# A change to a kernel

A Trainium2 kernel in raw Bass. Each change is traced through the code before it is run; then its result is given, and at the end why.

## The inputs

From the reference program:

~~~python
kernel_name = 'mk_conv_seq_d4_conv_nchw512_r2_d4b286'
~~~

The reference program's inputs, by name, type and shape:

~~~text
x: float32 [1, 256, 32, 32]
L0_conv_w_qkv: float32 [384, 256]
L0_conv_w_proj: float32 [256, 128]
L0_conv_b_proj: float32 [256]
L0_conv_pos_bias: float32 [1, 8, 16, 16]
L0_conv_gamma: float32 [256]
L0_conv_beta: float32 [256]
L1_conv_gn_gamma: float32 [256]
L1_conv_gn_beta: float32 [256]
L1_conv_wq: float32 [256, 256]
L1_conv_bq: float32 [256]
L1_conv_wk: float32 [256, 256]
L1_conv_bk: float32 [256]
L1_conv_wv: float32 [256, 256]
L1_conv_bv: float32 [256]
L1_conv_wo: float32 [256, 256]
L1_conv_bo: float32 [256]
L2_conv_gamma: float32 [256]
L2_conv_beta: float32 [256]
L2_conv_w_qkv: float32 [768, 256]
L2_conv_b_qkv: float32 [768]
L2_conv_w_proj: float32 [256, 256]
L2_conv_b_proj: float32 [256]
L3_conv_Wq: float32 [128, 256]
L3_conv_bq: float32 [128]
L3_conv_Wk: float32 [128, 256]
L3_conv_bk: float32 [128]
L3_conv_Wv: float32 [256, 256]
L3_conv_bv: float32 [256]
L3_conv_Ws: float32 [32, 256]
L3_conv_bs: float32 [32]
L3_conv_We: float32 [32, 256]
L3_conv_be: float32 [32]
~~~

## The kernel

This version passes the check below. Parts that the changes do not touch are left out, as marked.

~~~python
from contextlib import ExitStack
import concourse.bass as bass
from concourse import mybir
F32 = mybir.dt.float32
F32R = mybir.dt.float32r
ALU = mybir.AluOpType
ACT = mybir.ActivationFunctionType
AX = mybir.AxisListType
P = 128
C = 256
KC = C // P
N = 1024
HALF = 512
NH = 8
TILES = N // P
DP = 32
LEAD = 12
LAG = 2
STEPS = NH * TILES
E_BUFS = 4
LAYERS = 3
HEAD_DIM = (16, 32, 32)
POS_ROWS = 4
SPLIT_ROWS = tuple(3 * d + (POS_ROWS if d == 16 else 0) for d in HEAD_DIM)
SHIFT_ROWS = tuple(n + 2 for n in SPLIT_ROWS)
RING = 3
REC_PARTS = 8
NORM_GROUP = 8
EPS_LN = 1e-5
EPS_GN = (None, 1e5, 1e-5)
L3_COLS = 128 + 128 + 256 + 32
L3_DIM = 32
RES = 16
W_COLS = (3 * 128 + C, 4 * C, 4 * C)
def attention_chain(nc, x, w0, w1, w2, w3, pos_bias, cols, row3, out):
    ctx = ExitStack()
    with ctx:
        def sb(name, shape, dt=F32):
            return ctx.enter_context(nc.sbuf_tensor(name, shape, dt))
        def sem(name):
            return ctx.enter_context(nc.semaphore(name))
        X = sb("X", [P, KC, N])
        XN = sb("XN", [P, KC, N])
        q_full = sb("q_full", [P, 4, HALF])
        qH = sb("qH", [P, 2, N], F32R)
        qL = sb("qL", [P, 2, N], F32R)
        kH = sb("kH", [P, 2, N], F32R)
# ... lines 48 to 50 left out
        V = sb("V", [P, TILES, NH * DP])
        E = sb("E", [P, E_BUFS, N])
        ones = sb("ones", [P, P])
# ... lines 54 to 57 left out
        W = [sb(f"W{l}", [P, KC, W_COLS[l]]) for l in range(LAYERS)]
        W3 = sb("W3", [P, KC, L3_COLS + L3_DIM])
        col = sb("col", [P, 40])
# ... lines 61 to 72 left out
        qbias = sb("qbias", [P, 2])
# ... lines 74 to 90 left out
        QK3 = V[:, :, P:2 * P]
        S = ctx.enter_context(nc.psum_tensor("S", [P, 2 * RING, HALF], F32))
        B = S[:, 0:RING, :]
        A = S[:, RING:2 * RING, :]
        PV = ctx.enter_context(nc.psum_tensor("PV", [P, HALF], F32))
        M = ctx.enter_context(nc.psum_tensor("M", [P, HALF], F32))
        B_PROJ, GAM, BET = [(0, 1), (12, 13), (24, 25)], [(2, 3), (14, 15), (26, 27)], [(4, 5), (16, 17), (28, 29)]
        BQ, BK, BV = [None, (6, 7), (18, 19)], [None, (8, 9), (20, 21)], [None, (10, 11), (22, 23)]
        BE = 30
        x_in, cols_in, w_in, pos_dma, row_in, out_dma = (sem("x_in"), sem("cols_in"), [sem(f"w_in{l}") for l in range(4)],
                                                         sem("pos_dma"), sem("row_in"), sem("out_dma"))
        const_set, v_zero = sem("const_set"), sem("v_zero")
        pool_chain, dve_chain, act_chain = sem("pool_chain"), sem("dve_chain"), sem("act_chain")
        pos_ready, pos_rows = sem("pos_ready"), sem("pos_rows")
        xn_ready = sem("xn_ready")
        qbias_set = sem("qbias_set")
        proj_done, proj_used = sem("proj_done"), sem("proj_used")
        full_ready = sem("full_ready")
        split_ready = sem("split_ready")
        stack_dma = [sem(f"stack_dma{h}") for h in range(NH)]
        a_done, a_used = sem("a_done"), sem("a_used")
        negmax_ready, rows_done, rows_used = sem("negmax_ready"), sem("rows_done"), sem("rows_used")
        shift_dma = [sem(f"shift_dma{i}") for i in range(2)]
        b_done, e_ready, pv_done, pv_used = sem("b_done"), sem("e_ready"), sem("pv_done"), sem("pv_used")
        rec_ready, att_ready, att_tail = sem("rec_ready"), sem("att_ready"), sem("att_tail")
        out_done, x_ready = sem("out_done"), sem("x_ready")
        stats_in, stat_ready, stat_done = sem("stats_in"), sem("stat_ready"), sem("stat_done")
# ... lines 118 to 123 left out
            sem("ke_done"), sem("ke_used"), sem("vo_done"), sem("fin_ready"))
        UNITS = [[("q", 0, 0), ("q", 0, 1), ("k", 0, 0), ("k", 0, 1), ("v", 0, 4), ("v", 4, 4)]]
        for _ in range(2):
            UNITS.append([("q", 0, 0), ("q", 0, 1), ("k", 0, 0), ("k", 0, 1)] + [("v", t, 2) for t in (0, 2, 4, 6)]
                         + [("q", 1, 0), ("q", 1, 1), ("k", 1, 0), ("k", 1, 1)])
        UNIT0 = [sum(len(u) for u in UNITS[:l]) for l in range(LAYERS)]
        QK0 = [sum(sum(x[0] != "v" for x in u) for u in UNITS[:l]) for l in range(LAYERS)]
        def qk_index(l, n):
            return QK0[l] + sum(x[0] != "v" for x in UNITS[l][:n])
        LATE = [{}, {0: 8, 2: 9, 4: 10, 6: 11}, {0: 8, 2: 9, 4: 10, 6: 11}]
        STACK_DMAS = 6
        def stack_count(l):
            return 16 * STACK_DMAS * (l + 1)
        REC_LAYER = 3 * REC_PARTS + 3
        def rec_count(l, h):
            return l * REC_LAYER + (REC_PARTS * (h // 2 + 1) if h < 6 else 3 * REC_PARTS + (1 if h == 6 else 3))
        UNIT_ORDER = (0, 2, 1, 3)
        QUARTER = HALF // 2
        block = ctx.enter_context(nc.Block())
        def head_source(l, h):
            return (0, 16 * h) if l == 0 else (h // 4, DP * (h % 4))
        def load_stack(eng, l, h):
            c, p = head_source(l, h)
            rows = HEAD_DIM[l]
            for dst, src, blk in ((q_stack, qH, 0), (k_stack, kH, 0), (q_stack, qH, 1), (k_stack, kL, 1),
                                  (q_stack, qL, 2), (k_stack, kH, 2)):
                eng.dma_start(dst[rows * blk:rows * (blk + 1), h, :].bitcast(F32),
                              src[p:p + rows, c, :].bitcast(F32)).then_inc(stack_dma[h], 16)
        @block.sync
        def _(sp):
            for c in range(KC):
                sp.dma_start(X[:, c, :], x[c]).then_inc(x_in, 16)
                if c == 0:
                    sp.dma_start(W[0][:, :, :], w0).then_inc(w_in[0], 16)
            sp.dma_start(W[1][:, :, :], w1).then_inc(w_in[1], 16)
            sp.dma_start(W[2][:, :, :], w2).then_inc(w_in[2], 16)
            sp.dma_start(W3[:, :, :], w3).then_inc(w_in[3], 16)
            sp.dma_start(bias3[:, :], row3.to_broadcast([P, L3_COLS])).then_inc(row_in, 16)
            sp.wait_ge(pos_ready, 3)
            p0 = SPLIT_ROWS[0] - POS_ROWS
            highs, lows = posH[:, :].bitcast(F32), posL[:, :].bitcast(F32)
            for dst, r, src in ((q_stack, p0, highs), (q_stack, p0 + 1, lows), (k_stack, p0 + 2, highs),
                                (k_stack, p0 + 3, lows), (k_stack, p0, one_rows), (k_stack, p0 + 1, one_rows),
                                (q_stack, p0 + 2, one_rows), (q_stack, p0 + 3, one_rows),
                                (k_stack, p0 + 4, one_rows), (k_stack, p0 + 5, one_rows),
                                (k_stack, SPLIT_ROWS[1], one_rows), (k_stack, SPLIT_ROWS[1] + 1, one_rows)):
                sp.dma_start(dst[r:r + 1, :, :].bitcast(F32), src).then_inc(pos_rows, 16)
            def shift_rows(l, h):
                n = l * NH + h
                sp.wait_ge(rows_used, 2 * (n + 1))
                for r, src in ((0, mH), (1, mL)):
                    sp.dma_start(q_stack[SPLIT_ROWS[l] + r:SPLIT_ROWS[l] + r + 1, h, :].bitcast(F32)
                                 .rearrange("o (t c) -> o t c", t=TILES),
                                 src[:, n % 2, :].bitcast(F32)).then_inc(shift_dma[n % 2], 16)
            for l in range(LAYERS):
                sp.wait_ge(split_ready, QK0[l] + 4)
                if l:
                    sp.wait_ge(b_done, 2 * STEPS * l)
                for h in range(2):
                    load_stack(sp, l, h)
                for h in range(NH):
                    if h + 2 == 4 and l:
                        sp.wait_ge(split_ready, QK0[l] + 8)
                    if h + 2 < NH:
                        load_stack(sp, l, h + 2)
                    shift_rows(l, h)
            for n in range(4):
                sp.wait_ge(fin_ready, n + 1)
                sp.dma_start(out[n // 2, :, HALF * (n % 2):HALF * (n % 2 + 1)],
                             XN[:, n // 2, HALF * (n % 2):HALF * (n % 2 + 1)]).then_inc(out_dma, 16)
            sp.wait_ge(out_dma, 64)
        @block.gpsimd
        def _(pool):
            pool.memset(ident[:, :], 0.0).then_inc(pool_chain, 1)
            pool.memset(group_avg[:, :], 1.0 / NORM_GROUP).then_inc(pool_chain, 1)
            pool.memset(chan_avg[:, :], 1.0 / C).then_inc(const_set, 1)
            pool.memset(ones[:, :], 1.0).then_inc(const_set, 1)
            pool.memset(one_rows[:, :], 1.0).then_inc(pos_ready, 1)
            pool.memset(eps[:, 0:1], EPS_LN).then_inc(const_set, 1)
            pool.memset(eps[:, 1:2], EPS_GN[1]).then_inc(const_set, 1)
            pool.memset(eps[:, 2:3], EPS_GN[2]).then_inc(const_set, 1)
            pool.wait_ge(pool_chain, 2)
            pool.affine_select(out=ident[:, :], in_=ident[:, :], compare_op=ALU.not_equal, fill=1.0, base=0,
                               pattern=[[-1, P]], channel_multiplier=1).then_inc(const_set, 1)
            ga = group_avg[:, :].rearrange("p (g j) -> p g j", j=NORM_GROUP)
            pool.affine_select(out=ga, in_=ga, compare_op=ALU.is_ge, fill=0.0, base=0,
                               pattern=[[-NORM_GROUP, P // NORM_GROUP], [0, NORM_GROUP]],
                               channel_multiplier=1).then_inc(pool_chain, 1)
            pool.wait_ge(pool_chain, 3)
            pool.affine_select(out=ga, in_=ga, compare_op=ALU.is_ge, fill=0.0, base=NORM_GROUP - 1,
                               pattern=[[NORM_GROUP, P // NORM_GROUP], [0, NORM_GROUP]],
                               channel_multiplier=-1).then_inc(const_set, 1)
            pool.memset(V[:, :, :], 0.0).then_inc(v_zero, 1)
            for l in range(LAYERS):
                for h in range(NH):
                    n = l * NH + h
                    r = 64 * (h % 2)
                    last = h == NH - 1
                    if last:
                        pool.wait_ge(rec_ready, rec_count(l, h) - 1)
                    else:
                        pool.wait_ge(rec_ready, rec_count(l, h))
                    if h == 0 and l:
                        pool.wait_ge(out_done, 4 * l)
                    wide = QUARTER if last else HALF
                    for half in range(2):
                        src = slice(r + DP * half, r + DP * half + DP)
                        pool.tensor_tensor(att[DP * (h % 4):DP * (h % 4) + DP, h // 4, HALF * half:HALF * half + wide],
                                           pv_sb[src, h // 2 % 2, 0:wide], rec_sb[src, 0:wide], ALU.mult).then_inc(att_ready, 1)
        @block.scalar
        def _(act):
            act.dma_start(col[:, :], cols).then_inc(cols_in, 16)
            act.dma_start(pos_in[:, :, :], pos_bias[0]).then_inc(pos_dma, 16)
            chain = [0]
            def link(ins):
                chain[0] += 1
                ins.then_inc(act_chain, 1)
                act.wait_ge(act_chain, chain[0])
            def project_out(l, n):
                kind, c, half = UNITS[l][n]
                u = UNIT0[l] + n
                act.wait_ge(proj_done, u + 1)
                if kind == "v":
                    t, tiles = c, half
                    if l == 0:
                        act.activation(V[:, t:t + tiles, :].rearrange("p t (h d) -> p t h d", d=DP)[:, :, :, 0:16],
                                       B[:, u % RING, :].rearrange("p (t h d) -> p t h d", t=tiles, d=16),
                                       ACT.Copy).then_inc(proj_used, 1)
                    else:
                        act.activation(V[:, t:t + tiles, :], B[:, u % RING, :].rearrange("p (t d) -> p t d", t=tiles),
                                       ACT.Copy).then_inc(proj_used, 1)
                    return
                i = qk_index(l, n)
                high = (qH if kind == "q" else kH)[:, c, HALF * half:HALF * (half + 1)]
                scale = float(HEAD_DIM[l]) ** -0.5 if kind == "q" else 1.0
                bias = 0.0
                if l:
                    bias = qbias[:, c:c + 1] if kind == "q" else col[:, BK[l][c]:BK[l][c] + 1]
                if i >= 4:
                    act.wait_ge(split_ready, i - 3)
                act.activation(q_full[:, i % 4, :], B[:, u % RING, :], ACT.Identity, bias=bias,
                               scale=scale).then_inc(full_ready, 1)
                act.activation(high, B[:, u % RING, :], ACT.Identity, bias=bias, scale=scale).then_inc(proj_used, 1)
            def probabilities(l, s):
                g = l * STEPS + s
                if g >= E_BUFS:
                    act.wait_ge(pv_done, g + 1 - E_BUFS)
                for half in range(2):
                    v = 2 * g + half
                    act.wait_ge(b_done, v + 1)
                    act.activation(E[:, g % E_BUFS, HALF * half:HALF * (half + 1)], B[:, v % RING, :],
                                   ACT.Exp).then_inc(e_ready, 1)
            def pv_out(l, h):
                n = l * NH + h
                r = 64 * (h % 2)
                act.wait_ge(pv_done, TILES * (n + 1))
                if n >= 4:
                    before = (l, h - 4) if h >= 4 else (l - 1, h + NH - 4)
                    act.wait_ge(rec_ready, rec_count(*before))
                    act.wait_ge(att_ready, 2 * (n - 3))
                if l and h == 3:
                    act.wait_ge(att_tail, 2 * l)
                slot = h // 2 % 2
                act.activation(den_sb[r:r + 64, slot, :], PV[64:128, :], ACT.Copy).then_inc(pv_used, 1)
                act.activation(pv_sb[r:r + 64, slot, :], PV[0:64, :], ACT.Copy).then_inc(pv_used, 1)
            for l in range(LAYERS):
                if l == 1:
                    for i, u in enumerate(UNIT_ORDER):
                        cs = slice(HALF * (u % 2), HALF * (u % 2 + 1))
                        act.wait_ge(ln_in, i + 1)
                        act.activation(XN[:, u // 2, cs], att[:, u // 2, cs], ACT.Square).then_inc(sq_ready, 1)
                    act.wait_ge(ln_done, 3)
                    act.activation(rstd8[:, 0, :], M[:, 8:8 + TILES], ACT.Sqrt, bias=eps[:, 0:1]).then_inc(sd_ready, 1)
                    for i, u in enumerate(UNIT_ORDER):
                        c, cs = u // 2, slice(HALF * (u % 2), HALF * (u % 2 + 1))
                        act.wait_ge(ln_scaled, i + 1)
                        act.activation(X[:, c, cs], X[:, c, cs], ACT.Identity, scale=col[:, GAM[0][c]:GAM[0][c] + 1],
                                       bias=col[:, BET[0][c]:BET[0][c] + 1]).then_inc(ln_out, 1)
                if l:
                    act.wait_ge(stat_done, 2 * l)
                    act.activation(gsmall[:, 4, :], M[:, 4:6], ACT.Sqrt,
                                   bias=eps[:, l:l + 1]).then_inc(sd_ready, 1)
                    act.activation(spare[:, 1:2], eps[:, 0:1], ACT.Exp).then_inc(eps_read, 1)
                    act.wait_ge(qbias_set, l)
                for n in range(len(UNITS[l])):
                    if l == 0 and n == 4:
                        act.wait_ge(v_zero, 1)
                    project_out(l, n)
                for s in range(STEPS):
                    if s % TILES == 0 and s:
                        pv_out(l, s // TILES - 1)
                    probabilities(l, s)
                pv_out(l, NH - 1)
                if l < 2:
                    if l == 0:
                        act.wait_ge(const_set, 7)
                    else:
                        act.wait_ge(eps_read, 2)
                    act.activation(spare[:, 0:1], eps[:, 0:1], ACT.Sqrt).then_inc(eps_read, 1)
            act.wait_ge(row_in, 16)
            for c in range(2):
                act.wait_ge(ke_done, c + 1)
                act.activation(Ke[:, HALF * c:HALF * (c + 1)], S[0:L3_DIM, 2 + 3 * c, :], ACT.Identity,
                               bias=col[0:L3_DIM, BE:BE + 1]).then_inc(ke_used, 1)
            act.wait_ge(gate_sums, TILES)
            act.activation(gate[:, 1, :], gate[:, 0, :], ACT.Exp, scale=-1.0 / 128).then_inc(sd_ready, 1)
            act.wait_ge(max_ready, 1)
            for c in range(KC):
                act.activation(energy[:, 0, c, :], M[:, L3_DIM * c:L3_DIM * (c + 1)], ACT.Exp,
                               bias=esum[:, 0, c:c + 1], accum_out=esum[:, 1, c:c + 1]).then_inc(sd_ready, 1)
        @block.vector
        def _(dve):
            chain = [0]
            def link(ins):
                chain[0] += 1
                ins.then_inc(dve_chain, 1)
                dve.wait_ge(dve_chain, chain[0])
            dve.wait_ge(pos_dma, 16)
            pv_rows = pos_v[:, :, :].rearrange("p (y two) x -> p y two x", two=2)
            tmp_rows = pos_t[:, :, :].rearrange("p (y two) x -> p y two x", two=2)
# ... lines 344 to 357 left out
            link(dve.tensor_copy(pos_x[:, :, RES - 1, 1], pos_v[:, :, RES - 1]))
            dve.tensor_copy(posH[:, :], pos).then_inc(pos_ready, 1)
            dve.wait_ge(pos_ready, 2)
            dve.tensor_tensor(posL[:, :], pos, posH[:, :].bitcast(F32), ALU.subtract).then_inc(pos_ready, 1)
            dve.wait_ge(cols_in, 16)
            def split(l, n):
                kind, c, half = UNITS[l][n]
                i = qk_index(l, n)
                cols_ = slice(HALF * half, HALF * (half + 1))
                dve.wait_ge(proj_used, UNIT0[l] + n + 1)
                dve.tensor_tensor((qL if kind == "q" else kL)[:, c, cols_], q_full[:, i % 4, :],
                                  (qH if kind == "q" else kH)[:, c, cols_].bitcast(F32),
                                  ALU.subtract).then_inc(split_ready, 1)
            def maxima(l, a):
                n = l * NH + a // TILES
                for half in range(2):
                    u = 2 * (l * STEPS + a) + half
                    dve.wait_ge(a_done, u + 1)
                    if a % TILES == 0 and half == 0 and n >= 2:
                        dve.wait_ge(negmax_ready, n - 1)
                    dve.tensor_reduce(max16[:, n % 2, half * TILES + a % TILES:half * TILES + a % TILES + 1],
                                      A[:, u % RING, :], AX.X, ALU.max, negate=True).then_inc(a_used, 1)
                if a % TILES == TILES - 1:
                    dve.wait_ge(a_used, 2 * (l * STEPS + a + 1))
# ... lines 382 to 385 left out
            def max_rows(l, h):
                n = l * NH + h
                dve.wait_ge(rows_done, n + 1)
                if n >= 2:
                    dve.wait_ge(shift_dma[n % 2], 32 * (n // 2))
                dve.tensor_copy(mH[:, n % 2, :], M[0:TILES, 0:P]).then_inc(rows_used, 1)
                dve.wait_ge(rows_used, 2 * n + 1)
                dve.tensor_tensor(mL[:, n % 2, :], M[0:TILES, 0:P], mH[:, n % 2, :].bitcast(F32),
                                  ALU.subtract).then_inc(rows_used, 1)
            def reciprocals(l, pair, part):
                n = l * NH + 2 * pair
                if part == 0:
                    dve.wait_ge(pv_used, 2 * (n + 2))
                    dve.wait_ge(att_ready, 2 * n)
                    if l and pair == 0:
                        dve.wait_ge(att_tail, 2 * l)
                cs = slice(HALF // REC_PARTS * part, HALF // REC_PARTS * (part + 1))
                dve.reciprocal(rec_sb[:, cs], den_sb[:, pair % 2, cs]).then_inc(rec_ready, 1)
            def last_heads(l):
                n = l * NH + NH - 2
# ... lines 406 to 410 left out
                for part in range(2):
                    cs = slice(QUARTER * part, QUARTER * (part + 1))
                    dve.reciprocal(rec_sb[64:128, cs], den_sb[64:128, 1, cs]).then_inc(rec_ready, 1)
                dve.wait_ge(rec_ready, REC_LAYER * (l + 1))
                for half in range(2):
                    src = slice(64 + DP * half, 64 + DP * half + DP)
                    dve.tensor_tensor(att[P - DP:P, KC - 1, HALF * half + QUARTER:HALF * (half + 1)],
                                      pv_sb[src, 1, QUARTER:HALF], rec_sb[src, QUARTER:HALF],
                                      ALU.mult).then_inc(att_tail, 1)
            def group_norm(l):
                g = gsmall
                dve.wait_ge(stats_in, 4 * l)
                for c in range(KC):
                    dve.bn_aggr(mv[:, c, :], stats[:, c, :, :].rearrange("p a b -> p (a b)")).then_inc(stat_ready, 1)
                dve.wait_ge(stat_ready, 3 * l - 1)
                dve.wait_ge(stat_done, 2 * l - 1)
                link(dve.tensor_tensor(g[:, 1, :], mv[:, :, 0], M[:, 2:4], ALU.subtract))
                link(dve.tensor_tensor(g[:, 2, :], g[:, 1, :], g[:, 1, :], ALU.mult))
                dve.tensor_tensor(g[:, 3, :], g[:, 2, :], mv[:, :, 1], ALU.add).then_inc(stat_ready, 1)
                dve.wait_ge(sd_ready, l + 1)
                link(dve.reciprocal(g[:, 5, :], g[:, 4, :]))
                link(dve.tensor_tensor(g[:, 5, :], g[:, 5, :], col[:, GAM[l][0]:GAM[l][1] + 1], ALU.mult))
                link(dve.tensor_tensor(g[:, 6, :], g[:, 5, :], M[:, 2:4], ALU.mult))
                link(dve.tensor_tensor(g[:, 6, :], col[:, BET[l][0]:BET[l][1] + 1], g[:, 6, :], ALU.subtract))
                for c in range(KC):
                    dve.tensor_scalar(XN[:, c, :], X[:, c, :], g[:, 5, c:c + 1], g[:, 6, c:c + 1],
                                      ALU.mult, ALU.add).then_inc(xn_ready, 1)
                dve.tensor_scalar(qbias[:, :], col[:, BQ[l][0]:BQ[l][1] + 1], float(HEAD_DIM[l]) ** -0.5, None,
                                  ALU.mult).then_inc(qbias_set, 1)
            def unit_stats(u):
                dve.bn_stats(stats[:, u // 2, u % 2, :],
                             X[:, u // 2, HALF * (u % 2):HALF * (u % 2 + 1)]).then_inc(stats_in, 1)
            for l in range(LAYERS):
                if l:
                    group_norm(l)
                n_units = len(UNITS[l])
                late = set(LATE[l].values())
                for n in range(n_units):
# ... lines 449 to 471 left out
                for i, u in enumerate(UNIT_ORDER):
# ... lines 473 to 475 left out
                    dve.scalar_tensor_tensor(out=X[:, c, cs], in0=S[:, u, :], scalar=obias[:, c:c + 1],
                                             in1=X[:, c, cs], op0=ALU.add, op1=ALU.add).then_inc(x_ready, 1)
                    if l == 1 and i:
                        dve.wait_ge(x_ready, 4 * l + i)
# ... lines 480 to 483 left out
                if l == 0:
                    for i, u in enumerate(UNIT_ORDER):
                        c, half = u // 2, u % 2
                        cs = slice(HALF * half, HALF * (half + 1))
                        dve.wait_ge(ln_done, half + 1)
                        dve.tensor_tensor(att[:, c, cs], X[:, c, cs], S[:, 4 + half, :], ALU.subtract).then_inc(ln_in, 1)
                    dve.wait_ge(sd_ready, 1)
                    dve.reciprocal(rstd8[:, 1, :], rstd8[:, 0, :]).then_inc(rstd_ready, 1)
                    dve.wait_ge(ln_in, 4)
                    for i, u in enumerate(UNIT_ORDER):
                        c, half = u // 2, u % 2
                        cs = slice(HALF * half, HALF * (half + 1))
                        dve.wait_ge(ln_done, 4 + half)
                        dve.tensor_tensor(X[:, c, cs], att[:, c, cs], B[:, half, :], ALU.mult).then_inc(ln_scaled, 1)
                        if i >= 2:
                            dve.wait_ge(ln_out, i - 1)
                            unit_stats(UNIT_ORDER[i - 2])
                    for i in (2, 3):
                        dve.wait_ge(ln_out, i + 1)
                        unit_stats(UNIT_ORDER[i])
            dve.wait_ge(row_in, 16)
            for t in range(TILES):
                b = t % 2
                dve.wait_ge(t_done, t + 1)
                dve.tensor_tensor(QKV3[:, t, :], B[:, b, :], bias3[:, 0:HALF], ALU.add).then_inc(dve_chain, 1)
                chain[0] += 1
                dve.tensor_tensor(QS3[:, t, :], A[:, b, 0:L3_DIM], bias3[:, HALF:L3_COLS],
                                  ALU.add).then_inc(t_used, 1)
                dve.wait_ge(dve_chain, chain[0])
                link(dve.tensor_tensor(QK3[:, t, :], QKV3[:, t, 0:P], QKV3[:, t, P:2 * P], ALU.mult))
                dve.tensor_reduce(gate[:, 0, t:t + 1], QK3[:, t, :], AX.X, ALU.add).then_inc(gate_sums, 1)
            dve.wait_ge(sd_ready, 4)
            link(dve.tensor_scalar(gate[:, 2, :], gate[:, 1, :], 1.0, None, ALU.add))
            link(dve.reciprocal(gate[:, 3, :], gate[:, 2, :]))
            for t in range(TILES):
                dve.tensor_scalar(QS3[:, t, :], QS3[:, t, :], gate[:, 3, t:t + 1], None,
                                  ALU.mult).then_inc(qs_ready, 1)
            dve.wait_ge(en_done, 1)
            dve.tensor_reduce(esum[:, 0, :], M[:, 0:KC * L3_DIM].rearrange("p (c d) -> p c d", c=KC), AX.X, ALU.max,
                              negate=True).then_inc(max_ready, 1)
            dve.wait_ge(sd_ready, 6)
            link(dve.reciprocal(esum[:, 2, :], esum[:, 1, :]))
            for c in range(KC):
                dve.tensor_scalar(energy[:, 1, c, :], energy[:, 0, c, :], esum[:, 2, c:c + 1], None,
                                  ALU.mult).then_inc(attn3, 1)
            dve.wait_ge(at_done, 1)
            dve.tensor_copy(attT[:, :], M[0:L3_DIM, 0:C]).then_inc(at_used, 1)
            for u in range(4):
                c, half = u // 2, u % 2
                cs = slice(HALF * half, HALF * (half + 1))
                dve.wait_ge(vo_done, u + 1)
                dve.tensor_tensor(XN[:, c, cs], S[:, u, :], X[:, c, cs], ALU.add).then_inc(fin_ready, 1)
        @block.tensor
        def _(pe):
            def projection(l, n):
                kind, c, half = UNITS[l][n]
                u = UNIT0[l] + n
                src = X if l == 0 else XN
                if n >= RING:
                    pe.wait_ge(proj_used, u - RING + 1)
                if kind == "v":
                    t, tiles = c, half
                    wide = HALF // tiles
                    for j in range(tiles):
                        for kc in range(KC):
                            mm = pe.matmul(B[:, u % RING, wide * j:wide * (j + 1)],
                                           src[:, kc, P * (t + j):P * (t + j + 1)],
                                           W[l][:, kc, 2 * wide:3 * wide], start=(kc == 0), stop=(kc == KC - 1))
                else:
                    wide = P if l == 0 else C
                    off = (0 if kind == "q" else wide) + P * c
                    for kc in range(KC):
                        mm = pe.matmul(B[:, u % RING, :], W[l][:, kc, off:off + P],
                                       src[:, kc, HALF * half:HALF * (half + 1)],
                                       start=(kc == 0), stop=(kc == KC - 1))
                mm.then_inc(proj_done, 1)
            def scores_for_max(l, a, half):
                h, t = a // TILES, a % TILES
                u = 2 * (l * STEPS + a) + half
                if t == 0 and half == 0:
                    pe.wait_ge(stack_dma[h], stack_count(l))
                if u >= RING:
                    pe.wait_ge(a_used, u - RING + 1)
                pe.matmul(A[:, u % RING, :], q_stack[0:SPLIT_ROWS[l], h, P * t:P * (t + 1)],
                          k_stack[0:SPLIT_ROWS[l], h, HALF * half:HALF * (half + 1)],
                          start=True, stop=True).then_inc(a_done, 1)
            def transpose_max(l, h):
                n = l * NH + h
                pe.wait_ge(negmax_ready, n + 1)
                if n:
                    pe.wait_ge(rows_used, 2 * n)
                pe.transpose(M[0:TILES, 0:P], negmax[:, n % 2, :], ident[:, :]).then_inc(rows_done, 1)
            def scores(l, s, half):
                v = 2 * (l * STEPS + s) + half
                h, t = s // TILES, s % TILES
                if t == 0 and half == 0:
                    n = l * NH + h
                    pe.wait_ge(shift_dma[n % 2], 32 * (n // 2 + 1))
                if v >= RING:
                    pe.wait_ge(e_ready, v - RING + 1)
                pe.matmul(B[:, v % RING, :], k_stack[0:SHIFT_ROWS[l], h, P * t:P * (t + 1)],
                          q_stack[0:SHIFT_ROWS[l], h, HALF * half:HALF * (half + 1)],
                          start=True, stop=True).then_inc(b_done, 1)
            def values(l, s):
                g = l * STEPS + s
                h, t = s // TILES, s % TILES
                n = l * NH + h
                pe.wait_ge(e_ready, 2 * (g + 1))
                if t == 0 and n:
                    pe.wait_ge(pv_used, 2 * n)
                for part, lhs in enumerate((V[:, t, DP * h:DP * (h + 1)], ones[:, 0:DP])):
                    for half in range(2):
                        r = 64 * part + DP * half
                        mm = pe.matmul(PV[r:r + DP, :], lhs, E[:, g % E_BUFS, HALF * half:HALF * (half + 1)],
                                       start=(t == 0), stop=(t == TILES - 1))
                mm.then_inc(pv_done, 1)
            pe.wait_ge(const_set, 7)
            for l in range(LAYERS):
                pe.wait_ge(w_in[l], 16)
                if l == 0:
                    pe.wait_ge(x_in, 16 * KC)
                else:
                    pe.wait_ge(stat_ready, 3 * l - 1)
                    pe.matmul(M[:, 2:4], group_avg[:, :], mv[:, :, 0], start=True, stop=True).then_inc(stat_done, 1)
                    pe.wait_ge(stat_ready, 3 * l)
                    pe.matmul(M[:, 4:6], group_avg[:, :], gsmall[:, 3, :], start=True, stop=True).then_inc(stat_done, 1)
                    pe.wait_ge(xn_ready, 2 * l)
                late = set(LATE[l].values())
                for n in range(len(UNITS[l])):
                    if n not in late:
                        projection(l, n)
                if l == 0:
                    pe.wait_ge(pos_rows, 16 * 12)
                for a in range(LEAD):
                    for half in range(2):
                        scores_for_max(l, a, half)
                    if a in LATE[l]:
                        projection(l, LATE[l][a])
                    if a == TILES - 1:
                        transpose_max(l, 0)
                pe.wait_ge(proj_used, UNIT0[l] + len(UNITS[l]))
                for s in range(0, STEPS, 2):
                    if s >= LAG:
                        values(l, s - LAG)
                        values(l, s - LAG + 1)
                    if s % TILES == TILES - 4 and s // TILES + 1 < NH:
                        transpose_max(l, s // TILES + 1)
# ... lines 631 to 638 left out
                if l:
                    for c in range(KC):
                        for kc in range(KC):
                            mm = pe.matmul(M[:, c:c + 1], W[l][:, kc, wo + P * c:wo + P * (c + 1)],
                                           col[:, BV[l][kc]:BV[l][kc] + 1], start=(kc == 0), stop=(kc == KC - 1))
                    mm.then_inc(vb_done, 1)
                pe.wait_ge(e_ready, 2 * STEPS * (l + 1))
                pe.wait_ge(a_used, 2 * STEPS * (l + 1))
                for kc in range(KC):
# ... lines 648 to 650 left out
                    for u in UNIT_ORDER:
# ... lines 652 to 654 left out
                        if kc == KC - 1:
                            mm.then_inc(out_done, 1)
                if l == 0:
                    for half in range(2):
                        pe.wait_ge(x_ready, 2 * (half + 1))
                        for kc in range(KC):
                            mm = pe.matmul(S[:, 4 + half, :], chan_avg[:, :], X[:, kc, HALF * half:HALF * (half + 1)],
                                           start=(kc == 0), stop=(kc == KC - 1))
                        mm.then_inc(ln_done, 1)
                    for t in range(TILES):
                        if t % 4 == 0:
                            pe.wait_ge(sq_ready, 2 + 2 * (t // 4))
                        for kc in range(KC):
                            mm = pe.matmul(M[:, 8 + t:9 + t], XN[:, kc, P * t:P * (t + 1)], chan_avg[:, 0:1],
                                           start=(kc == 0), stop=(kc == KC - 1))
                    mm.then_inc(ln_done, 1)
                    pe.wait_ge(rstd_ready, 1)
                    for t in range(TILES):
                        mm = pe.matmul(B[:, t // 4, P * (t % 4):P * (t % 4 + 1)],
                                       rstd8[:, 1, t:t + 1].to_broadcast([P, P]), ident[:, :], start=True, stop=True)
                        if t % 4 == 3:
                            mm.then_inc(ln_done, 1)
            pe.wait_ge(w_in[3], 16)
            pe.wait_ge(x_ready, 4 * LAYERS)
            for c in range(2):
                for kc in range(KC):
                    mm = pe.matmul(S[0:L3_DIM, 2 + 3 * c, :], W3[:, kc, L3_COLS:L3_COLS + L3_DIM],
                                   X[:, kc, HALF * c:HALF * (c + 1)], start=(kc == 0), stop=(kc == KC - 1))
                mm.then_inc(ke_done, 1)
            for t in range(TILES):
                b = t % 2
# ... lines 686 to 690 left out
                for kc in range(KC):
                    mm = pe.matmul(A[:, b, 0:L3_DIM], X[:, kc, P * t:P * (t + 1)], W3[:, kc, HALF:L3_COLS],
                                   start=(kc == 0), stop=(kc == KC - 1))
                mm.then_inc(t_done, 1)
            for c in range(KC):
                for t in range(TILES):
                    if c == 0:
                        pe.wait_ge(qs_ready, t + 1)
                    mm = pe.matmul(M[:, L3_DIM * c:L3_DIM * (c + 1)], QKV3[:, t, 256 + P * c:256 + P * (c + 1)],
                                   QS3[:, t, :], start=(t == 0), stop=(t == TILES - 1))
            mm.then_inc(en_done, 1)
            for c in range(KC):
                pe.wait_ge(attn3, c + 1)
                mm = pe.transpose(M[0:L3_DIM, P * c:P * (c + 1)], energy[:, 1, c, :], ident[:, :])
            mm.then_inc(at_done, 1)
            pe.wait_ge(at_used, 1)
            pe.wait_ge(ke_used, 2)
# ... lines 708 to 711 left out
def kernel(**inputs):
# ... lines 713 to 716 left out
    def chunks(w):
        return np.ascontiguousarray(w.reshape(KC, P, -1).transpose(1, 0, 2))
    wp0 = np.zeros((NH, DP, C), np.float32)
    wp0[:, 0:16] = g["L0_conv_w_proj"].T.reshape(NH, 16, C)
    w0 = chunks(np.concatenate([g["L0_conv_w_qkv"].T, wp0.reshape(NH * DP, C)], 1))
# ... lines 722 to 737 left out
    args = [nc.dram_tensor(n, a.shape, mybir.dt.from_np(a.dtype), kind="ExternalInput").ap() for n, a in arrays.items()]
    out = nc.dram_tensor("out_dram", (KC, P, N), F32, kind="ExternalOutput").ap()
# ... lines 740 to 743 left out
~~~

## The check

Each version is built for the chip and then run in the instruction-level simulator with its race detector on. The run must end, and the outputs must be finite and agree with the reference within bounds. A version can fail by a data race, a semaphore race, a deadlock, NaN or inf, wrong values, a read of memory that it has not written, or a refusal by the build. The simulator fills memory that was never written with NaN and refuses most reads of bytes that still belong to an earlier tile.

## Change 1, to the kernel above

~~~diff
--- before.py
+++ after.py
@@ -97,15 +97,16 @@
         B_PROJ, GAM, BET = [(0, 1), (12, 13), (24, 25)], [(2, 3), (14, 15), (26, 27)], [(4, 5), (16, 17), (28, 29)]
         BQ, BK, BV = [None, (6, 7), (18, 19)], [None, (8, 9), (20, 21)], [None, (10, 11), (22, 23)]
         BE = 30
-        x_in, cols_in, w_in, pos_dma, row_in, out_dma = (sem("x_in"), sem("cols_in"), [sem(f"w_in{l}") for l in range(4)],
+        x_in, cols_in, w_in, w_v, pos_dma, row_in, out_dma = ([sem(f"x_in{i}") for i in range(2)], sem("cols_in"),
+                                                         [sem(f"w_in{l}") for l in range(4)], sem("w_v"),
                                                          sem("pos_dma"), sem("row_in"), sem("out_dma"))
-        const_set, v_zero = sem("const_set"), sem("v_zero")
+        const_set, ones_set, v_zero = sem("const_set"), sem("ones_set"), sem("v_zero")
         pool_chain, dve_chain, act_chain = sem("pool_chain"), sem("dve_chain"), sem("act_chain")
         pos_ready, pos_rows = sem("pos_ready"), sem("pos_rows")
         xn_ready = sem("xn_ready")
         qbias_set = sem("qbias_set")
         proj_done, proj_used = sem("proj_done"), sem("proj_used")
-        full_ready = sem("full_ready")
+        full_ready, full_late = sem("full_ready"), sem("full_late")
         split_ready = sem("split_ready")
         stack_dma = [sem(f"stack_dma{h}") for h in range(NH)]
         a_done, a_used = sem("a_done"), sem("a_used")
@@ -130,7 +131,7 @@
         QK0 = [sum(sum(x[0] != "v" for x in u) for u in UNITS[:l]) for l in range(LAYERS)]
         def qk_index(l, n):
             return QK0[l] + sum(x[0] != "v" for x in UNITS[l][:n])
-        LATE = [{}, {0: 8, 2: 9, 4: 10, 6: 11}, {0: 8, 2: 9, 4: 10, 6: 11}]
+        LATE = [{}, {1: 8, 3: 9, 5: 10, 7: 11}, {1: 8, 3: 9, 5: 10, 7: 11}]
         STACK_DMAS = 6
         def stack_count(l):
             return 16 * STACK_DMAS * (l + 1)
@@ -151,10 +152,11 @@
                               src[p:p + rows, c, :].bitcast(F32)).then_inc(stack_dma[h], 16)
         @block.sync
         def _(sp):
-            for c in range(KC):
-                sp.dma_start(X[:, c, :], x[c]).then_inc(x_in, 16)
-                if c == 0:
-                    sp.dma_start(W[0][:, :, :], w0).then_inc(w_in[0], 16)
+            sp.dma_start(W[0][:, :, 0:2 * P], w0[:, :, 0:2 * P]).then_inc(w_in[0], 16)
+            for half in range(2):
+                sp.dma_start(X[:, :, HALF * half:HALF * (half + 1)],
+                             x[:, :, HALF * half:HALF * (half + 1)].rearrange("c p n -> p c n")).then_inc(x_in[half], 16)
+            sp.dma_start(W[0][:, :, 2 * P:], w0[:, :, 2 * P:]).then_inc(w_v, 16)
             sp.dma_start(W[1][:, :, :], w1).then_inc(w_in[1], 16)
             sp.dma_start(W[2][:, :, :], w2).then_inc(w_in[2], 16)
             sp.dma_start(W3[:, :, :], w3).then_inc(w_in[3], 16)
@@ -194,10 +196,10 @@
             sp.wait_ge(out_dma, 64)
         @block.gpsimd
         def _(pool):
+            pool.memset(ones[:, :], 1.0).then_inc(ones_set, 1)
             pool.memset(ident[:, :], 0.0).then_inc(pool_chain, 1)
             pool.memset(group_avg[:, :], 1.0 / NORM_GROUP).then_inc(pool_chain, 1)
             pool.memset(chan_avg[:, :], 1.0 / C).then_inc(const_set, 1)
-            pool.memset(ones[:, :], 1.0).then_inc(const_set, 1)
             pool.memset(one_rows[:, :], 1.0).then_inc(pos_ready, 1)
             pool.memset(eps[:, 0:1], EPS_LN).then_inc(const_set, 1)
             pool.memset(eps[:, 1:2], EPS_GN[1]).then_inc(const_set, 1)
@@ -259,10 +261,10 @@
                 bias = 0.0
                 if l:
                     bias = qbias[:, c:c + 1] if kind == "q" else col[:, BK[l][c]:BK[l][c] + 1]
-                if i >= 4:
+                if n in LATE[l].values():
                     act.wait_ge(split_ready, i - 3)
-                act.activation(q_full[:, i % 4, :], B[:, u % RING, :], ACT.Identity, bias=bias,
-                               scale=scale).then_inc(full_ready, 1)
+                    act.activation(q_full[:, i % 4, :], B[:, u % RING, :], ACT.Identity, bias=bias,
+                                   scale=scale).then_inc(full_late, 1)
                 act.activation(high, B[:, u % RING, :], ACT.Identity, bias=bias, scale=scale).then_inc(proj_used, 1)
             def probabilities(l, s):
                 g = l * STEPS + s
@@ -316,7 +318,7 @@
                 pv_out(l, NH - 1)
                 if l < 2:
                     if l == 0:
-                        act.wait_ge(const_set, 7)
+                        act.wait_ge(const_set, 6)
                     else:
                         act.wait_ge(eps_read, 2)
                     act.activation(spare[:, 0:1], eps[:, 0:1], ACT.Sqrt).then_inc(eps_read, 1)
@@ -364,6 +366,16 @@
                 kind, c, half = UNITS[l][n]
                 i = qk_index(l, n)
                 cols_ = slice(HALF * half, HALF * (half + 1))
+                late = n in LATE[l].values()
+                if not late:
+                    dve.wait_ge(proj_done, UNIT0[l] + n + 1)
+                    scale = float(HEAD_DIM[l]) ** -0.5 if kind == "q" else 1.0
+                    bias = 0.0
+                    if l:
+                        bias = qbias[:, c:c + 1] if kind == "q" else col[:, BK[l][c]:BK[l][c] + 1]
+                    dve.tensor_scalar(q_full[:, i % 4, :], B[:, (UNIT0[l] + n) % RING, :], scale, bias,
+                                      ALU.mult, ALU.add).then_inc(full_ready, 1)
+                    dve.wait_ge(full_ready, 4 * l + n + 1)
                 dve.wait_ge(proj_used, UNIT0[l] + n + 1)
                 dve.tensor_tensor((qL if kind == "q" else kL)[:, c, cols_], q_full[:, i % 4, :],
                                   (qH if kind == "q" else kH)[:, c, cols_].bitcast(F32),
@@ -419,6 +431,9 @@
                                       ALU.mult).then_inc(att_tail, 1)
             def group_norm(l):
                 g = gsmall
+                dve.tensor_scalar(qbias[:, :], col[:, BQ[l][0]:BQ[l][1] + 1], float(HEAD_DIM[l]) ** -0.5, None,
+                                  ALU.mult).then_inc(qbias_set, 1)
+                dve.wait_ge(qbias_set, l)
                 dve.wait_ge(stats_in, 4 * l)
                 for c in range(KC):
                     dve.bn_aggr(mv[:, c, :], stats[:, c, :, :].rearrange("p a b -> p (a b)")).then_inc(stat_ready, 1)
@@ -432,11 +447,10 @@
                 link(dve.tensor_tensor(g[:, 5, :], g[:, 5, :], col[:, GAM[l][0]:GAM[l][1] + 1], ALU.mult))
                 link(dve.tensor_tensor(g[:, 6, :], g[:, 5, :], M[:, 2:4], ALU.mult))
                 link(dve.tensor_tensor(g[:, 6, :], col[:, BET[l][0]:BET[l][1] + 1], g[:, 6, :], ALU.subtract))
-                for c in range(KC):
-                    dve.tensor_scalar(XN[:, c, :], X[:, c, :], g[:, 5, c:c + 1], g[:, 6, c:c + 1],
+                for u in UNIT_ORDER:
+                    c, cs = u // 2, slice(HALF * (u % 2), HALF * (u % 2 + 1))
+                    dve.tensor_scalar(XN[:, c, cs], X[:, c, cs], g[:, 5, c:c + 1], g[:, 6, c:c + 1],
                                       ALU.mult, ALU.add).then_inc(xn_ready, 1)
-                dve.tensor_scalar(qbias[:, :], col[:, BQ[l][0]:BQ[l][1] + 1], float(HEAD_DIM[l]) ** -0.5, None,
-                                  ALU.mult).then_inc(qbias_set, 1)
             def unit_stats(u):
                 dve.bn_stats(stats[:, u // 2, u % 2, :],
                              X[:, u // 2, HALF * (u % 2):HALF * (u % 2 + 1)]).then_inc(stats_in, 1)
@@ -535,12 +549,17 @@
                 dve.tensor_tensor(XN[:, c, cs], S[:, u, :], X[:, c, cs], ALU.add).then_inc(fin_ready, 1)
         @block.tensor
         def _(pe):
-            def projection(l, n):
+            def keep_warm(n):
+                for _ in range(n):
+                    pe.matmul(PV[:, 0:P], ones[:, :], ones[:, :], start=True, stop=True)
+            def projection(l, n, chunks=range(KC)):
                 kind, c, half = UNITS[l][n]
                 u = UNIT0[l] + n
                 src = X if l == 0 else XN
-                if n >= RING:
+                if n >= RING and 0 in chunks:
                     pe.wait_ge(proj_used, u - RING + 1)
+                    if n < 4 + RING:
+                        pe.wait_ge(full_ready, 4 * l + min(n - RING + 1, 4))
                 if kind == "v":
                     t, tiles = c, half
                     wide = HALF // tiles
@@ -552,11 +571,12 @@
                 else:
                     wide = P if l == 0 else C
                     off = (0 if kind == "q" else wide) + P * c
-                    for kc in range(KC):
+                    for kc in chunks:
                         mm = pe.matmul(B[:, u % RING, :], W[l][:, kc, off:off + P],
                                        src[:, kc, HALF * half:HALF * (half + 1)],
                                        start=(kc == 0), stop=(kc == KC - 1))
-                mm.then_inc(proj_done, 1)
+                if KC - 1 in chunks:
+                    mm.then_inc(proj_done, 1)
             def scores_for_max(l, a, half):
                 h, t = a // TILES, a % TILES
                 u = 2 * (l * STEPS + a) + half
@@ -597,19 +617,31 @@
                         mm = pe.matmul(PV[r:r + DP, :], lhs, E[:, g % E_BUFS, HALF * half:HALF * (half + 1)],
                                        start=(t == 0), stop=(t == TILES - 1))
                 mm.then_inc(pv_done, 1)
-            pe.wait_ge(const_set, 7)
+            pe.wait_ge(ones_set, 1)
+            keep_warm(18)
+            pe.wait_ge(const_set, 6)
             for l in range(LAYERS):
                 pe.wait_ge(w_in[l], 16)
                 if l == 0:
-                    pe.wait_ge(x_in, 16 * KC)
+                    pe.wait_ge(x_in[0], 16)
                 else:
+                    keep_warm(14)
                     pe.wait_ge(stat_ready, 3 * l - 1)
                     pe.matmul(M[:, 2:4], group_avg[:, :], mv[:, :, 0], start=True, stop=True).then_inc(stat_done, 1)
+                    keep_warm(3)
                     pe.wait_ge(stat_ready, 3 * l)
                     pe.matmul(M[:, 4:6], group_avg[:, :], gsmall[:, 3, :], start=True, stop=True).then_inc(stat_done, 1)
-                    pe.wait_ge(xn_ready, 2 * l)
+                    keep_warm(6)
+                    pe.wait_ge(xn_ready, 4 * (l - 1) + 2)
                 late = set(LATE[l].values())
                 for n in range(len(UNITS[l])):
+                    if n == 1:
+                        if l:
+                            pe.wait_ge(xn_ready, 4 * l)
+                        else:
+                            pe.wait_ge(x_in[1], 16)
+                    if n == 4 and l == 0:
+                        pe.wait_ge(w_v, 16)
                     if n not in late:
                         projection(l, n)
                 if l == 0:
@@ -617,8 +649,10 @@
                 for a in range(LEAD):
                     for half in range(2):
                         scores_for_max(l, a, half)
+                    if a + 1 in LATE[l]:
+                        projection(l, LATE[l][a + 1], (0,))
                     if a in LATE[l]:
-                        projection(l, LATE[l][a])
+                        projection(l, LATE[l][a], (1,))
                     if a == TILES - 1:
                         transpose_max(l, 0)
                 pe.wait_ge(proj_used, UNIT0[l] + len(UNITS[l]))
~~~

### Trace

1. Hunks in order.
- Semaphores: `x_in` becomes two. `w_v`, `ones_set` and `full_late` are new.
- `LATE` keys move from 0/2/4/6 to 1/3/5/7.
- SP: W[0] is loaded as columns 0:256 and 256:640, X as column halves.
- Pool: the `ones` memset comes first, on its own semaphore.
- ACT: the `q_full` write stays only for late units. The `const_set` target drops from 7 to 6.
- DVE `split`: early units write `q_full` from PSUM bank B[u%3].
- `group_norm`: qbias moves to the front, and XN is written in four pieces.
- PE: `keep_warm` writes PV. `projection` takes chunks and waits on `full_ready`. The layer-start waits change, and each late projection is split over two trips.

2. Loads. Unit 0 is q, half 0. It reads W[0] columns 0:128 and X columns 0:512 of both chunks, covered by `pe.wait_ge(w_in[l], 16)` and `pe.wait_ge(x_in[0], 16)`. Units 1 and 3 read half 1, covered at n == 1 by `pe.wait_ge(x_in[1], 16)`. k reads columns 128:256, in the first DMA. v reads `2 * wide:3 * wide` with wide = 128, so 256:384, covered at n == 4 by `w_v`. The projection matrix at 384:640 lies in the same second DMA and is read later by the same PE. `x[c]` is [P, N], so "c p n -> p c n" matches X[:, :, half]. Each new semaphore has one DMA of 16. This closes.

3. Constants. `const_set` is now incremented by chan_avg, three eps memsets, ident and the last group_avg select: 6, equal to both printed waits. `ones` is read by `keep_warm(18)` after `ones_set` 1, and later by `values` on that same PE. The reduced target loses nothing.

4. Does `keep_warm` overwrite PV while ACT still reads it? At layer 0 nothing has used PV. Before layer 1 or 2, ACT's last PV read is the pv_sb copy of head 7. `last_heads` reads pv_sb for head 7 into att, and the output projection consumes att. Its exact waits are among the left-out lines, and the earlier version needed them for att itself. Also, `keep_warm` is followed by `values(l, 0)`, whose first matmul in each 32-partition strip has start=True. By the Trainium skill's PSUM page that clears the written bits of the bank in that quadrant, so the ones products are overwritten. Matmuls complete in program order on PE. PV is safe on the printed dataflow.

5. Early split counts. Non-v early units are n = 0..3 in every layer. DVE adds 4 to `full_ready` per layer, so the wait `4 * l + n + 1` is 1..4, 5..8, 9..12: exact. Only DVE increments it, since late ACT writes use `full_late`, so no other increment can meet the wait. The subtraction then waits for `proj_used`, so high is written. The read of `q_full` after its write on the same engine is held by the `full_ready` wait.

6. Reuse of B. Unit n uses bank n%3 because UNIT0 is 0, 6, 18. At n = 3 PE waits `proj_used` u-2 and `full_ready` 4l+1: both readers of bank 0 are done. At n = 4, 5, 6 the counts are +2, +3, +4. n = 7 needs only unit 4, a v unit. Layer 0 stops at n = 5 with `full_ready` 3; unit 3 in bank 0 is next overwritten by `scores` v = 0. Before it, `scores_for_max` waited on stack_dma[0], issued after `sp.wait_ge(split_ready, QK0[l] + 4)`, and split 3 follows full 3. This closes too.

7. q_full and qH reuse. Late layer 1 units have i = 8..11 and wait split_ready 5..8, so the DVE reads of slots 0..3 are done. In layer 2 DVE writes i = 12..15 after its own `dve.wait_ge(qbias_set, l)`, which waits for a DVE instruction that follows its late subtractions. ACT's early write of qH no longer waits on `split_ready`. Is the old content still being read? Layer l-1's stack DMAs were waited for by PE through `stack_dma[h]`, and those DMAs followed split_ready counts 4, 8 and 12. ACT's new write follows PE's `proj_done` of the next layer. The lost wait is replaced by that chain.

8. qbias. Its write in layer 2 follows DVE's late splits, which waited `proj_used` for ACT's readers. DVE reads it after `dve.wait_ge(qbias_set, l)`; ACT waits the same count. A float scale with a [P,1] fp32 pointer bias suits tensor_scalar; for layer 0 both are floats. ACT and DVE may round q differently by a last bit, but low = q_full - high absorbs the difference.

9. XN order 0, 2, 1, 3 gives half 0 of both chunks first. PE waits 4(l-1)+2 = 2 or 6 for unit 0, then 4 or 8 from n = 1. The v units come after that. Correct.

10. Late projections. a = 0 runs unit 8, kc 0 (start); a = 1 runs kc 1 (stop) and increments `proj_done`. Next are 2/3, 4/5 and 6/7, the last just before `transpose_max(l, 0)`. Between the halves PE writes only A banks, so the open group in B bank 2, 0, 1 or 2 keeps its bits. Chunk 0 carries the `proj_used` wait. Some of the DVE loop that places late splits is left out; if it follows LATE as PE does, split 8 comes at a = 1, after PE can issue kc 1. SP needs the late splits only before loading head 4, after head 1's rows. No cycle appears.

11. One place remains: ACT `high` and DVE `q_full` both wait only for `proj_done` u+1, then read the same bank B[u%3] on all quadrants. Nothing orders these two reads. The Trainium skill's PSUM page warns that ScalarE-read against VectorE-read on one bank and quadrant raises PSUM_COLLISION on the chip. The check here is the simulator's race detector. Two reads leave no value in doubt, and both precede PE's overwrite by step 6. Whether the detector reports a read against a read is not settled by the printed lines; a memory race in the ordinary sense needs a write.

12. Weighing. Counts, coverage, slot reuse and numerics close. The riskiest new access is DVE's read of B beside ACT's; its later overwrite is closed by `pe.wait_ge(full_ready, 4 * l + min(n - RING + 1, 4))`. The remaining risk is a bank conflict report for the paired reads, possible but not certain. The forecast is a pass, with B as the alternative.

Verdict before the run: it passes the check (chance of passing: 69 in 100).

### Result

The version failed with a data race.

~~~text
PsumBankConflict: PSUM bank conflict (core 0): DVE READ(S) and the earlier Activation READ(S) both use PSUM bank 0, partitions 0-31, and nothing orders them: the earlier instruction is Activation instruction #3 and engine DVE is only synchronized with Activation instructions through #0.
Prior Instruction I-402 : ACT Activation wait:S[proj_done]>=1 out=[dt.float32r@qH_set:[[2048, 128], [1, 512]]] in=[dt.float32@S_set:[[3072, 128], [1, 512]], 0, 0.25, 0] func=ActivationFunctionType.Identity  update:S[proj_used]++1
Current Instruction I-1618 : DVE TensorScalarPtr wait:S[proj_done]>=1 out=[dt.float32@q_full_set:[[2048, 128], [1, 512]]] in=[dt.float32@S_set:[[3072, 128], [1, 512]], 0.25, 0] op0=AluOpType.mult reverse0=False op1=AluOpType.add reverse1=False apply_transpose=False is_tensor_scalar_addr=False is_scalar_tensor_tensor=False is_tensor_tensor_scan=False negate_second_output=False  update:S[full_ready]++1
~~~

## Trying a fix

Step 11 names this fault. Activation I-402 and DVE I-1618 both wait only for `proj_done` 1 and read `S` bank 0, with scale 0.25, in layer 0's unit 0. The repair must order these reads for every early unit, and `split` does so for all.

~~~diff
--- before.py
+++ after.py
@@ -368,6 +368,6 @@
                 cols_ = slice(HALF * half, HALF * (half + 1))
                 late = n in LATE[l].values()
+                dve.wait_ge(proj_used, UNIT0[l] + n + 1)
                 if not late:
-                    dve.wait_ge(proj_done, UNIT0[l] + n + 1)
                     scale = float(HEAD_DIM[l]) ** -0.5 if kind == "q" else 1.0
                     bias = 0.0
@@ -377,5 +377,4 @@
                                       ALU.mult, ALU.add).then_inc(full_ready, 1)
                     dve.wait_ge(full_ready, 4 * l + n + 1)
-                dve.wait_ge(proj_used, UNIT0[l] + n + 1)
                 dve.tensor_tensor((qL if kind == "q" else kL)[:, c, cols_], q_full[:, i % 4, :],
                                   (qH if kind == "q" else kH)[:, c, cols_].bitcast(F32),
~~~

The `proj_used` wait now stands before DVE's read of B, and ACT raises that count with its own read, itself after `proj_done`. ACT's next read of that bank follows a PE write that comes after `full_ready`. No count changes, and ACT's early units wait on nothing of DVE's within the layer, so no cycle appears. The remaining risk is a second fault that the first hid, around the warming matmuls or the left-out late-split loop. Chance of passing: 87 in 100.

The patched version passed the check.

The run confirms that ordering DVE's read of B after ACT's removes the conflict, in a version not run on a chip. The patch cures the fault and gives up the overlap of the two reads. "ACT's early units wait on nothing of DVE's within the layer" is false: ACT waits for `qbias_set` when l > 0, and unit 3's `proj_done` needs `full_ready` of unit 0. Those waits concern earlier work, so no cycle follows.

## Why change 1 failed

The deciding rule is on the Trainium skill's PSUM page: two engines may not access one bank and quadrant at once, two reads included. Before the change ACT made both reads of B in its own order, and DVE's `split` read only `q_full` and the high part, after `proj_used`. On a chip the reads would collide if they overlapped: that page measured mostly wrong data for ScalarE and VectorE reads that collide. This kernel on a chip: not run.

The trace in hindsight. Step 11 found the exact pair, wrote "Nothing orders these two reads" and cited the collision rule, then set it aside with "Two reads leave no value in doubt" and "a memory race in the ordinary sense needs a write". The first is false, and the second does not bear on this rule. The cited page says that colliding readers mostly get wrong data, and the check counts the conflict as a data race without a write. The two waits with the same target and bank showed it before the run.

Step 12 relies on `pe.wait_ge(full_ready, 4 * l + min(n - RING + 1, 4))`, which orders PE's later overwrite after DVE's read and does nothing between DVE and ACT. Step 6 is right about that overwrite but asked only about reuse of the bank. The patched version keeps that wait, because DVE still reads B there. The counts of steps 3, 5 and 10 hold.

To carry over. When a change moves one of two PSUM reads to another engine, check that a wait, direct or through a chain of waits, orders the two readers of each bank and quadrant, not only the readers against the next matmul; ScalarE and VectorE reads collide with each other.
